# A change to a kernel

A Trainium2 kernel in Tile for eight cores. Each change is traced through the code before it is run; then its result is given, and at the end why.

## The inputs

From the reference program:

~~~python
kernel_name = 'mk_xattn_ffn_d1_seqx_r2_d8ec2c'
~~~

The reference program's inputs, by name, type and shape, before any split over the cores:

~~~text
x: bfloat16 [8, 100, 512]
ctx_1024: bfloat16 [8, 722, 512]
L0_xattn_in_proj_w: bfloat16 [1536, 512]
L0_xattn_in_proj_b: bfloat16 [1536]
L0_xattn_out_proj_w: bfloat16 [512, 512]
L0_xattn_out_proj_b: bfloat16 [512]
L0_xattn_wq: bfloat16 [512, 512]
L0_xattn_bq: bfloat16 [512]
L0_xattn_wk: bfloat16 [512, 512]
L0_xattn_bk: bfloat16 [512]
L0_xattn_wv: bfloat16 [512, 512]
L0_xattn_bv: bfloat16 [512]
L0_xattn_w1: bfloat16 [2048, 512]
L0_xattn_b1: bfloat16 [2048]
L0_xattn_w2: bfloat16 [512, 2048]
L0_xattn_b2: bfloat16 [512]
L0_xattn_g1: bfloat16 [512]
L0_xattn_be1: bfloat16 [512]
L0_xattn_g2: bfloat16 [512]
L0_xattn_be2: bfloat16 [512]
L0_xattn_g3: bfloat16 [512]
L0_xattn_be3: bfloat16 [512]
L0_ffn_Wg: bfloat16 [512, 8]
L0_ffn_w1: bfloat16 [512, 2048]
L0_ffn_w2: bfloat16 [2048, 512]
~~~

## The kernel

This version passes the check below.

~~~python
from concourse import mybir
import concourse.bass as bass
BF = mybir.dt.bfloat16
F32 = mybir.dt.float32
ACT = mybir.ActivationFunctionType
ALU = mybir.AluOpType
AX = mybir.AxisListType
T = 100
M = 722
D = 512
KD = 4
EPS = 1e-05
SCALE = 1.0 / (512.0 ** 0.5)
ALL = ("core_a", "core_b", "hbm")
GROUPS = [list(range(8))]
MB = [(b * 128, 128 if b < 5 else 82) for b in range(6)]
ROWS = [
    ("a", "in_proj_b", 12),
    ("g", "g1", 4),
    ("g", "out_proj_b", 4),
    ("b", "bv", 4),
    ("b", "be1", 4),
    ("b", "g2", 4),
    ("b", "be2", 4),
    ("c", "b1", 2),
    ("c", "b2", 4),
    ("c", "be2c", 4),
    ("c", "g3", 4),
    ("c", "be3", 4),
]
def input_shard_spec():
    return {
        "x": (ALL, None, None),
        "ctx_1024": (ALL, None, None),
        "L0_xattn_out_proj_w": (("core_a", "core_b"), None),
        "L0_xattn_wq": (None, ("core_a", "core_b")),
        "L0_xattn_wk": (None, "hbm"),
        "L0_xattn_wv": (ALL, None),
        "L0_xattn_w1": (ALL, None),
        "L0_xattn_b1": (ALL,),
        "L0_xattn_w2": (None, ALL),
    }
def kernel(tc, ins, outs):
    E = mybir.EngineType
    with (
        tc.sbuf_pool(name="sb", bufs=1) as sb,
        tc.psum_pool(name="ps", bufs=1) as ps,
        tc.manual_schedule(engines={E.PE, E.Pool, E.DVE, E.Activation, E.SP}),
    ):
        body(tc, ins, outs[0], sb, ps)
def body(tc, ins, out, sb, ps):
    nc = tc.nc
    V, S, G, PE, SP = nc.vector, nc.scalar, nc.gpsimd, nc.tensor, nc.sync
    def tile(shape, dt, name):
        return sb.tile(shape, dt, name=name)
    def acc(name):
        return (
            ps.tile([128, 512], F32, name=name + "A", tag="accA", bufs=1)[:, 0:256],
            ps.tile([128, 512], F32, name=name + "B", tag="accB", bufs=1)[:, 0:256],
        )
    def mm(name, dt=F32):
        return ps.tile([128, 512 if dt == F32 else 1024], dt, name=name, tag="mm", bufs=3)
    def pre(name, dt=F32):
        return ps.tile([128, 512 if dt == F32 else 1024], dt, name=name, tag="pre", bufs=2)
    def pair(p):
        return p[:, 0 : 2 * T].rearrange("p (a b) -> p a b", a=2)
    def W(nm):
        return ins["L0_xattn_" + nm]
    def after(dma, ins_):
        tc.add_manual_dep(dma.ins, ins_.ins.name, mybir.DependencyInfo(mybir.DependencyClass.Sync, mybir.DependencyReason.DATA), reason="dma order")
    ident = tile([128, 128], BF, "ident")
    G.memset(ident[:], 0.0)
    G.affine_select(out=ident[:], in_=ident[:], compare_op=ALU.not_equal, fill=1.0, base=0,
                    pattern=[[-1, 128]], channel_multiplier=1)
    warm = tile([128, 128], BF, "warm")
    V.memset(warm[:], 0.0)
    mhalf = tile([128, 1], F32, "mhalf")
    V.memset(mhalf[:], -0.5)
    ones1 = tile([1, T], BF, "ones1")
    V.memset(ones1[:], 1.0)
    mod4 = tile([128, 4], F32, "mod4")
    V.tensor_reduce(out=mod4[:], in_=ident[:].rearrange("p (a j) -> p j a", j=4), axis=AX.X, op=ALU.add)
    spread = tile([128, 512], BF, "spread")
    V.tensor_copy(spread[:].rearrange("p (a j) -> p a j", j=4), ident[:].unsqueeze(2).to_broadcast([128, 128, 4]))
    x_sb = tile([T, D], BF, "x_sb")
    SP.dma_start(out=x_sb[:], in_=ins["x"].rearrange("b t d -> (b t) d"))
    inw = W("in_proj_w").rearrange("(m k p) d -> m p k d", m=3, p=128)
    wq_s = tile([128, KD, D], BF, "wq_s")
    for h in range(2):
        SP.dma_start(out=wq_s[:, 2 * h : 2 * h + 2, :], in_=inw[0][:, 2 * h : 2 * h + 2, :])
    vecs, row, nrow = {}, {}, {}
    bq_x = tile([128, KD], BF, "bq_x")
    def load_vecs(grp, names, eng):
        if grp not in vecs:
            n = sum(c for g, _, c in ROWS if g == grp)
            vecs[grp], nrow[grp] = tile([128, 128], BF, "vecs" + grp), n
            G.memset(vecs[grp][:], 0.0)
            r = 0
            for g, nm, c in ROWS:
                if g == grp:
                    row[nm] = (grp, r, c)
                    r += c
        for nm in names:
            _, r, c = row[nm]
            d = eng.dma_start(out=vecs[grp][r : r + c, :], in_=W(nm.removesuffix("c")).rearrange("(r c) -> r c", c=128))
        return d
    wo_sh = tile([128, D], BF, "wo_sh")
    SP.dma_start(out=wo_sh[:], in_=W("out_proj_w")[:, :])
    wk_s = tile([128, KD, D], BF, "wk_s")
    tab = tile([1, 1], F32, "tab")
    tab_done = S.copy(tab[:], mhalf[0:1, :])
    after(load_vecs("a", ["in_proj_b"], S), tab_done)
    S.dma_start(out=wk_s[:, :, 0:256], in_=inw[1][:, :, 0:256])
    half = nc.sync.partition_id() % 2
    wv_s = tile([128, KD, 256], BF, "wv_s")
    SP.dma_start(out=wv_s[:], in_=inw[2][:, :, bass.ds(half * 256, 256)])
    SP.dma_start(out=wk_s[:, :, 256:512], in_=inw[1][:, :, 256:512])
    load_vecs("g", ["g1", "out_proj_b"], SP)
    wk_sh = tile([128, KD, 256], BF, "wk_sh")
    SP.dma_start(out=wk_sh[:], in_=W("wk").rearrange("(p k) d -> p k d", p=128))
    wq_c = tile([128, KD, 128], BF, "wq_c")
    SP.dma_start(out=wq_c[:], in_=W("wq").rearrange("(p k) d -> p k d", p=128))
    wv_sh = tile([64, D], BF, "wv_sh")
    SP.dma_start(out=wv_sh[:], in_=W("wv")[:, :])
    w1_sh = tile([128, 2, D], BF, "w1_sh")
    mem = tile([128, 6, D], BF, "mem")
    ctx = ins["ctx_1024"].rearrange("b m d -> (b m) d")
    wg = tile([128, KD, 8], BF, "wg")
    def spare(nm):
        return ps.tile([128, 512], F32, name=nm, tag="dum", bufs=1)
    dum = {"t": spare("dum0")}
    def keep(n, w=512):
        for _ in range(n):
            PE.matmul(dum["t"][:, 0:w], warm[:], warm[:, 0:1].to_broadcast([128, w]), start=True, stop=True)
    keep(6)
    mc = tile([1, 128], BF, "mc")
    ec = tile([1, 8, 128], BF, "ec")
    m1 = [tile([128, 128], BF, "m1%d" % h) for h in range(2)]
    e1 = [tile([128, 8, 128], BF, "e1%d" % h) for h in range(2)]
    m2a = tile([128, 258], BF, "m2a")
    e2a = tile([128, 8, 258], BF, "e2a")
    m2b = tile([128, 256], BF, "m2b")
    e2b = tile([128, 8, 256], BF, "e2b")
    m3 = tile([128, KD * 256], BF, "m3")
    e3 = tile([128, 8, KD * 256], BF, "e3")
    m5 = tile([128, 2], BF, "m5")
    e5 = tile([128, 8, 2], BF, "e5")
    m4 = [tile([128, D], BF, "m4%d" % h) for h in range(2)]
    e4 = [tile([128, 8, D], BF, "e4%d" % h) for h in range(2)]
    PIECES = [(0, 128), (128, 128), (256, 160), (416, 96)]
    fin = [tile([T, w], BF, "fin%d" % i) for i, (_, w) in enumerate(PIECES)]
    eo = [tile([T, 8, 256], BF, "eo%d" % i) for i in range(2)]
    pairs = {"c": (ec, mc), "1a": (e1[0], m1[0]), "1b": (e1[1], m1[1]), "2a": (e2a, m2a), "2b": (e2b, m2b), "3": (e3, m3),
             "5": (e5, m5), "4a": (e4[0], m4[0]), "4b": (e4[1], m4[1]), **{"o%d" % i: (eo[o // 256][:, :, o % 256 : o % 256 + w], fin[i]) for i, (o, w) in enumerate(PIECES)}}
    order = list(pairs)
    with tc.collective(replica_groups=GROUPS, shared_outs=[e[:] for e, _ in pairs.values()], sems=len(pairs)) as cc:
        def bcast(nm):
            dst, src = pairs[nm]
            i = order.index(nm)
            inc = cc.remote_dma_broadcast_einops(dst[:], src[:], remote_sem=cc.sems[i], repeat="R p f -> S p R f")
            cc.wait_inc(cc.sems[i], inc, acquire=[dst[:]])
        vT_f, vT_b = {}, {}
        def load_cols(grp, f32=True):
            n = nrow[grp]
            p = mm("vps" + grp, BF)
            PE.transpose(p[:, 0:n], vecs[grp][0:n, :], ident[0:n, 0:n])
            if f32:
                vT_f[grp] = tile([128, n], F32, "vTf" + grp)
                V.tensor_copy(vT_f[grp][:], p[:, 0:n])
            vT_b[grp] = tile([128, n], BF, "vTb" + grp)
            (S.copy if f32 else V.tensor_copy)(vT_b[grp][:], p[:, 0:n])
        def vT(nm, k):
            g, r, _ = row[nm]
            return vT_f[g][:, r + k : r + k + 1]
        def vB(nm, k):
            g, r, _ = row[nm]
            return vT_b[g][:, r + k : r + k + 1]
        def rows(p, nm, start, stop=False):
            g, r, _ = row[nm]
            for k in range(KD):
                PE.matmul(p(k), ident[:, r + k : r + k + 1].to_broadcast([128, T]), vecs[g][:, :],
                          start=start(k), stop=stop and k == KD - 1)
        def stat_tiles(nm, n=2):
            st = tile([T, n + 1, 6], F32, "st" + nm)
            G.memset(st[:, n, :], 0.0)
            G.memset(st[:, n, 2:3], D * EPS)
            return st, tile([T, 2], F32, "mv" + nm), tile([T, 1], F32, "rs" + nm)
        def scale_eps(t, l):
            V.tensor_scalar(out=t[0][:, 2, 2:3], in0=l, scalar1=D * EPS, scalar2=l, op0=ALU.mult, op1=ALU.mult)
        def stats_second(st, mv, rs, src, i=1):
            V.bn_stats(st[:, i, :], src)
            V.bn_aggr(mv[:], st[:].rearrange("p a b -> p (a b)"))
            G.tensor_tensor(out=rs[:], in0=mv[:, 1:2], in1=mhalf[0:T, :], op=ALU.pow)
        def stats(srcs, t):
            st, mv, rs = t
            V.bn_stats(st[:, 0, :], srcs[0])
            stats_second(st, mv, rs, srcs[1])
            return mv, rs
        def center(srcs, mv, gain, nm):
            n = tile([T, D], BF, "n" + nm)
            for h in range(2):
                c = slice(h * 256, (h + 1) * 256)
                V.scalar_tensor_tensor(out=n[:, c], in0=srcs[h], scalar=mv[:, 0:1], in1=gain[:, c], op0=ALU.subtract, op1=ALU.mult)
            return n
        def diag(rs, nm):
            dr = tile([T, T], BF, "dr" + nm)
            S.activation(out=dr[:], in_=ident[0:T, 0:T], func=ACT.Copy, scale=rs[:])
            return dr
        def scale_T(n, dr, nm, pT=None, then=None):
            dst = tile([128, KD, T], BF, "T" + nm)
            pT = pT or [mm("pT%s%d" % (nm, h)) for h in range(2)]
            for k in range(KD):
                PE.matmul(pT[k // 2][:, (k % 2) * T : (k % 2 + 1) * T], n[:, k * 128 : (k + 1) * 128], dr[:], start=True, stop=True)
            if then:
                then()
            copy2(dst, pT[0], pT[1])
            return dst
        def gain_rows(nm, dt=BF):
            p = pre("p" + nm)
            rows(lambda k: p[0:T, k * 128 : (k + 1) * 128], nm, lambda k: k == 0, True)
            t = tile([T, D], dt, "rows_" + nm)
            S.copy(t[:], p[0:T, :])
            return t
        def copy2(dst, p0, p1):
            V.tensor_copy(dst[:, 0:2, :], pair(p0))
            S.copy(dst[:, 2:4, :], pair(p1))
        def proj_T(lhs, rhs, nm, scale, bias=None):
            dst = tile([128, KD, T], BF, nm)
            for h in range(2):
                p = mm("p%s%d" % (nm, h))
                for j in range(2):
                    o = 2 * h + j
                    for k in range(KD):
                        PE.matmul(p[:, j * T : (j + 1) * T], lhs(k, o), rhs[:, k, :], start=(k == 0), stop=(k == KD - 1))
                if bias is not None:
                    V.scalar_tensor_tensor(out=dst[:, 2 * h : 2 * h + 2, :], in0=pair(p), scalar=scale,
                                           in1=bias[:, 2 * h : 2 * h + 2].unsqueeze(2).to_broadcast([128, 2, T]),
                                           op0=ALU.mult, op1=ALU.add)
                elif h == 0:
                    V.tensor_scalar(out=dst[:, 0:2, :], in0=pair(p), scalar1=scale, scalar2=None, op0=ALU.mult)
                else:
                    S.mul(dst[:, 2:4, :], pair(p), scale)
            return dst
        mv0, rs0 = stats([x_sb[:, 0:256], x_sb[:, 256:512]], stat_tiles("0"))
        G.dma_start(out=bq_x[:], in_=W("bq").rearrange("(p k) -> p k", k=KD))
        load_vecs("b", ["bv", "be1"], G)
        G.dma_start(out=w1_sh[:], in_=W("w1").rearrange("(k p) d -> p k d", p=128))
        load_vecs("b", ["g2", "be2"], G)
        wqT = tile([128, KD, D], BF, "wqT")
        def wq_T(h, i, p):
            for j in range(2):
                for kk in range(2):
                    b = 2 * i + j
                    PE.transpose(p[:, j * 256 + kk * 128 : j * 256 + kk * 128 + 128], wq_s[:, 2 * h + kk, b * 128 : (b + 1) * 128], ident[:])
            (V.tensor_copy if h == 1 else S.copy)(wqT[:, 2 * i : 2 * i + 2, h * 256 : (h + 1) * 256],
                                                  p[:, 0:512].rearrange("p (a b) -> p a b", a=2))
        t_n = tile([T, D], BF, "t_n")
        V.tensor_scalar(out=t_n[:], in0=x_sb[:], scalar1=mv0[:, 0:1], scalar2=rs0[:], op0=ALU.subtract, op1=ALU.mult)
        wq_T(0, 0, mm("pwq00", BF))
        wq_T(0, 1, mm("pwq01", BF))
        wq_T(1, 0, mm("pwq10", BF))
        tT = tile([128, KD, T], BF, "tT")
        pt = [ps.tile([128, 1024], BF, name="ptT%d" % h, tag="acc" + "AB"[h], bufs=1) for h in range(2)]
        for k in range(KD):
            PE.transpose(pt[k // 2][:, (k % 2) * T : (k % 2 + 1) * T], t_n[:, k * 128 : (k + 1) * 128], ident[0:T, 0:T])
        copy2(tT, pt[0], pt[1])
        wq_T(1, 1, pre("pwq11", BF))
        pwo = pre("pwo", BF)
        for k in range(KD):
            PE.transpose(pwo[:, k * 128 : (k + 1) * 128], wo_sh[:, k * 128 : (k + 1) * 128], ident[:])
        woT = tile([128, KD, 128], BF, "woT")
        S.copy(woT[:], pwo[:, 0:512].rearrange("p (k f) -> p k f", k=KD))
        load_cols("a")
        qT = proj_T(lambda k, o: wqT[:, k, o * 128 : (o + 1) * 128], tT, "qT", 1.0, vT_f["a"][:, 0:KD])
        pb = pre("pb")
        def b_part(b):
            for k in range(KD):
                PE.matmul(pb[:, b * 128 : (b + 1) * 128], wv_s[:, k, b * 128 : (b + 1) * 128], woT[:, k, :],
                          start=(k == 0), stop=(k == KD - 1))
        b_part(0)
        b_part(1)
        V.tensor_copy(m1[0][:], pb[:, 0:128])
        bcast("1a")
        S.copy(m1[1][:], pb[:, 128:256])
        bcast("1b")
        gT = proj_T(lambda k, o: wk_s[:, k, o * 128 : (o + 1) * 128], qT, "gT", SCALE)
        pcr = pre("pcr")
        for k in range(KD):
            PE.matmul(pcr[0:1, 0:128], vB("in_proj_b", 8 + k), woT[:, k, :], start=(k == 0), stop=(k == KD - 1))
        mc_done = S.copy(mc[:], pcr[0:1, 0:128])
        bcast("c")
        st1, st2, st3, st4 = [stat_tiles(nm, 3 if nm == "3" else 2) for nm in "1234"]
        d = SP.dma_start(out=mem[:, 0:3, :], in_=ctx[0:384, :].rearrange("(k p) d -> p k d", p=128))
        after(d, mc_done)
        load_cols("g")
        g1c = tile([128, KD], F32, "g1c")
        V.tensor_copy(g1c[:, 0:2], vT_f["g"][:, 0:2])
        V.tensor_scalar(out=g1c[:, 2:4], in0=vT_f["g"][:, 2:4], scalar1=-1.0, scalar2=None, op0=ALU.mult)
        psc = mm("psc")
        for k in range(KD):
            PE.matmul(psc[0:T, 0:T], gT[:, k, :], tT[:, k, :], start=(k == 0), stop=(k == KD - 1))
        pa = pre("pa")
        for k in range(KD):
            PE.matmul(pa[:, 0:256], wq_c[:, k, :], wk_sh[:, k, :], start=(k == 0), stop=(k == KD - 1))
        for j in range(2):
            for k in range(KD):
                PE.matmul(pa[:, 256 + j : 257 + j], wk_sh[:, k, j * 128 : (j + 1) * 128], bq_x[:, k : k + 1],
                          start=(k == 0), stop=(k == KD - 1))
        nmx = tile([T, 1], F32, "nmx")
        V.tensor_reduce(out=nmx[:], in_=psc[0:T, 0:T], axis=AX.X, op=ALU.max, negate=True)
        p_sb = tile([T, T], BF, "p_sb")
        rsum = tile([T, 1], F32, "rsum")
        S.activation(out=p_sb[:], in_=psc[0:T, 0:T], func=ACT.Exp, bias=nmx[:], accum_out=rsum[:])
        m2_done = S.copy(m2a[:], pa[:, 0:258])
        bcast("2a")
        d = SP.dma_start(out=mem[:, 3:5, :], in_=ctx[384:640, :].rearrange("(k p) d -> p k d", p=128))
        after(d, m2_done)
        SP.dma_start(out=mem[0:82, 5, :], in_=ctx[640:722, :])
        w2_sh = tile([128, KD, 256], BF, "w2_sh")
        SP.dma_start(out=w2_sh[:], in_=W("w2").rearrange("(k p) d -> p k d", p=128))
        wgl = tile([128, 32], BF, "wgl")
        SP.dma_start(out=wgl[:], in_=ins["L0_ffn_Wg"].rearrange("(p j) e -> p (j e)", p=128))
        f1 = tile([128, KD, 2048], BF, "f1")
        f1_src = ins["L0_ffn_w1"].rearrange("(k p) f -> p k f", p=128)
        SP.dma_start(out=f1[:, 0:2, 0:256], in_=f1_src[:, 0:2, 0:256])
        load_vecs("c", ["b1", "b2", "be2c", "g3", "be3"], G)
        ptn = pre("ptn")
        PE.matmul(ptn[0:T, :], ident[0:T, 0:T], t_n[:], start=True, stop=False)
        ppt = mm("ppt", BF)
        PE.transpose(ppt[0:T, 0:T], p_sb[:], ident[0:T, 0:T])
        rows(lambda k: ptn[0:T, k * 128 : (k + 1) * 128], "out_proj_b", lambda k: False)
        pT = tile([T, T], BF, "pT")
        V.tensor_copy(pT[:], ppt[0:T, 0:T])
        dl = tile([T, T], BF, "dl")
        V.tensor_scalar(out=dl[:], in0=ident[0:T, 0:T], scalar1=rsum[:], scalar2=None, op0=ALU.mult)
        sT = tile([128, KD, T], BF, "sT")
        pst = [mm("psT%d" % h) for h in range(2)]
        for k in range(KD):
            PE.matmul(pst[k // 2][:, (k % 2) * T : (k % 2 + 1) * T], t_n[:, k * 128 : (k + 1) * 128], pT[:], start=True, stop=True)
        PE.matmul(ptn[0:T, :], ones1[:], ec[:, 0::2, :], start=False, stop=True)
        copy2(sT, pst[0], pst[1])
        tnb = tile([T, D], BF, "tnb")
        S.copy(tnb[:], ptn[0:T, :])
        scale_eps(st1, rsum[:])
        a_sa = acc("a_sa")
        def sa_part(h, ks):
            for k in ks:
                PE.matmul(a_sa[h][0:T, :], sT[:, k, :], e1[k % 2][:, 4 * h + k // 2 : 4 * h + 4 : 2, :],
                          start=(k == 0), stop=False)
        for h in range(2):
            sa_part(h, (0, 2))
        for h in range(2):
            sa_part(h, (1, 3))
            PE.matmul(a_sa[h][0:T, :], dl[:], tnb[:, h * 256 : (h + 1) * 256], start=False, stop=True)
        memT = tile([128, KD, M], BF, "memT")
        def mem_T(part, h):
            p = pre("pmT%d%d" % (part, h), BF)
            o0 = 384 * part
            w = (384, 338)[part]
            for j in range(2):
                for b in range(3):
                    o, n = MB[3 * part + b]
                    c = j * w + b * 128
                    PE.transpose(p[:, c : c + n], mem[0:n, 3 * part + b, (2 * h + j) * 128 : (2 * h + j + 1) * 128], ident[0:n, 0:n])
            return memT[:, 2 * h : 2 * h + 2, o0 : o0 + w], p[:, 0 : 2 * w].rearrange("p (a b) -> p a b", a=2)
        sa = [a_sa[h][0:T, :] for h in range(2)]
        mv1, rs1 = stats(sa, st1)
        pwv = mm("pwv", BF)
        for k in range(KD):
            PE.transpose(pwv[:, k * 64 : (k + 1) * 64], wv_sh[:, k * 128 : (k + 1) * 128], ident[0:64, 0:64])
        S.copy(m2b[:], pwv[:, 0:256])
        bcast("2b")
        mT00, mT01 = mem_T(0, 0), mem_T(0, 1)
        n1 = tile([T, D], BF, "n1")
        V.tensor_scalar(out=n1[:, 0:256], in0=sa[0], scalar1=mv1[:, 0:1], scalar2=None, op0=ALU.subtract)
        S.activation(out=n1[:, 256:512], in_=sa[1], func=ACT.Identity, scale=-1.0, bias=mv1[:, 0:1])
        S.copy(*mT00)
        load_cols("b", False)
        pw1 = mm("pw1", BF)
        for k in range(KD):
            for j in range(2):
                PE.transpose(pw1[:, k * 256 + j * 128 : k * 256 + j * 128 + 128], w1_sh[:, j, k * 128 : (k + 1) * 128], ident[:])
        dr1 = tile([T, T], BF, "dr1")
        V.tensor_scalar(out=dr1[:], in0=ident[0:T, 0:T], scalar1=rs1[:], scalar2=None, op0=ALU.mult)
        bqs = tile([128, KD], F32, "bqs")
        V.tensor_scalar(out=bqs[:].rearrange("p (a b) -> p a b", a=2), in0=e2a[:, 0:2, 256:258], scalar1=SCALE, scalar2=None, op0=ALU.mult)
        x1T = tile([128, KD, T], BF, "T1")
        pT1 = [ps.tile([128, 512], F32, name="pT1%d" % h, tag="acc" + "AB"[h], bufs=1) for h in range(2)]
        for k in range(KD):
            PE.matmul(pT1[k // 3][:, (k % 3) * T : (k % 3 + 1) * T], n1[:, k * 128 : (k + 1) * 128], dr1[:], start=True, stop=True)
        V.tensor_tensor(out=x1T[:, 0:3, :], in0=pT1[0][:, 0 : 3 * T].rearrange("p (a b) -> p a b", a=3),
                        in1=g1c[:, 0:3].unsqueeze(2).to_broadcast([128, 3, T]), op=ALU.mult)
        S.activation(out=x1T[:, 3, :], in_=pT1[1][:, 0:T], func=ACT.Copy, scale=g1c[:, 3:4])
        prc = spare("prc")
        for o in range(KD):
            for k in range(KD):
                PE.matmul(prc[:, o : o + 1], e2a[:, 2 * k + o // 2, (o % 2) * 128 : (o % 2) * 128 + 128], vB("be1", k),
                          start=(k == 0), stop=(k == KD - 1))
        mT10 = mem_T(1, 0)
        rcs = tile([128, KD], F32, "rcs")
        V.scalar_tensor_tensor(out=rcs[:], in0=prc[:, 0:KD], scalar=SCALE, in1=bqs[:], op0=ALU.mult, op1=ALU.add)
        V.tensor_copy(*mT01)
        S.copy(m3[:], pw1[:])
        bcast("3")
        pr = spare("pr")
        cT = proj_T(lambda k, o: e2a[:, 2 * k + o // 2, (o % 2) * 128 : (o % 2) * 128 + 128], x1T, "cT", SCALE, rcs)
        mT11 = mem_T(1, 1)
        V.tensor_copy(*mT10)
        S.copy(*mT11)
        CH = [(0, 384), (384, 338)]
        mx = tile([T, 2], F32, "mx")
        nmx = tile([T, 2], F32, "nmx_c")
        pe = tile([T, M], BF, "pe")
        sm = tile([T, 2], F32, "sm")
        pcs = [mm("pcs%d" % c) for c in range(2)]
        def scores(c):
            o, n = CH[c]
            for k in range(KD):
                PE.matmul(pcs[c][0:T, 0:n], cT[:, k, :], memT[:, k, o : o + n], start=(k == 0), stop=(k == KD - 1))
        scores(0)
        scores(1)
        def w2_T(hh, p):
            for j in range(2):
                for kk in range(2):
                    k = 2 * hh + kk
                    c = j * 256 + kk * 128
                    PE.transpose(p[:, c : c + 128], w2_sh[:, k, j * 128 : (j + 1) * 128], ident[:])
            return p
        pw20 = w2_T(0, ps.tile([128, 1024], BF, name="pw20", tag="accA", bufs=1))
        pb1 = pre("pb1")
        for j in range(2):
            for k in range(KD):
                PE.matmul(pb1[:, j : j + 1], m3[:, k * 256 + j * 128 : k * 256 + j * 128 + 128], vB("be2", k),
                          start=(k == 0), stop=False)
            r = row["b1"][1]
            PE.matmul(pb1[:, j : j + 1], vecs["c"][:, :], ident[:, r + j : r + j + 1], start=False, stop=True)
        rows(lambda k: pr[0:T, k * 128 : (k + 1) * 128], "bv", lambda k: k == 0)
        rows(lambda k: pr[0:T, k * 128 : (k + 1) * 128], "be1", lambda k: False)
        for k in range(KD):
            PE.matmul(pr[0:T, k * 128 : (k + 1) * 128], x1T[:, k, :], ident[:, :], start=False, stop=(k == KD - 1))
        V.tensor_reduce(out=nmx[:, 0:1], in_=pcs[0][0:T, 0:384], axis=AX.X, op=ALU.max, negate=True)
        S.activation(out=pe[:, 0:384], in_=pcs[0][0:T, 0:384], func=ACT.Exp, bias=nmx[:, 0:1], accum_out=sm[:, 0:1])
        V.tensor_reduce(out=mx[:, 0:1], in_=pcs[1][0:T, 0:338], axis=AX.X, op=ALU.max, negate=True)
        V.tensor_tensor(out=nmx[:, 1:2], in0=nmx[:, 0:1], in1=mx[:, 0:1], op=ALU.min)
        V.tensor_copy(m5[:], pb1[:, 0:2])
        bcast("5")
        a0 = tile([T, 1], F32, "a0")
        S.activation(out=a0[:], in_=nmx[:, 0:1], func=ACT.Exp, bias=nmx[:, 1:2], scale=-1.0)
        S.activation(out=pe[:, 384:722], in_=pcs[1][0:T, 0:338], func=ACT.Exp, bias=nmx[:, 1:2], accum_out=sm[:, 1:2])
        da = tile([T, T], BF, "da")
        V.tensor_scalar(out=da[:], in0=ident[0:T, 0:T], scalar1=a0[:], scalar2=None, op0=ALU.mult)
        g2r = tile([T, D], BF, "rows_g2")
        pg2 = pre("pg2")
        rows(lambda k: pg2[0:T, k * 128 : (k + 1) * 128], "g2", lambda k: k == 0, True)
        peT = tile([128, 6, T], BF, "peT")
        ppe = [mm("ppe0"), mm("ppe1", BF), pre("ppe2")]
        V.tensor_copy(m4[0][:], pw20[:, 0:512])
        bcast("4a")
        for b in range(6):
            o, n = MB[b]
            i, j = (0, b) if b < 2 else (2, 0) if b == 2 else (1, b - 3)
            if b < 3:
                PE.matmul(ppe[i][:, j * T : (j + 1) * T], pe[:, o : o + n], da[:], start=True, stop=True)
            else:
                PE.transpose(ppe[i][0:n, j * T : (j + 1) * T], pe[:, o : o + n], ident[0:T, 0:T])
        V.tensor_copy(peT[:, 0:2, :], pair(ppe[0]))
        S.copy(peT[:, 2, :], ppe[2][:, 0:T])
        V.tensor_copy(peT[:, 3:5, :], pair(ppe[1]))
        V.tensor_copy(peT[0:82, 5, :], ppe[1][0:82, 2 * T : 3 * T])
        S.copy(g2r[:], pg2[0:T, :])
        rb = tile([T, D], BF, "rb")
        S.copy(rb[:], pr[0:T, :])
        dum["t"] = spare("dum1")
        f2 = tile([128, 16, D], BF, "f2")
        f2_src = ins["L0_ffn_w2"].rearrange("(k p) f -> p k f", p=128)
        a_ca = acc("a_ca")
        uT = tile([128, KD, T], BF, "uT")
        put = [mm("puT%d" % h) for h in range(2)]
        def u_part(h, bs):
            for j in range(2):
                d = 2 * h + j
                for b in bs:
                    o, n = MB[b]
                    PE.matmul(put[h][:, j * T : (j + 1) * T], mem[0:n, b, d * 128 : (d + 1) * 128], peT[0:n, b, :],
                              start=(j == 0 and b == 0), stop=(j == 1 and b == 5))
        u_part(0, (0, 1, 2))
        u_part(0, (3, 4, 5))
        u_part(1, (0, 1, 2))
        u_part(1, (3, 4, 5))
        copy2(uT, put[0], put[1])
        l2 = tile([T, 1], F32, "l2")
        V.scalar_tensor_tensor(out=l2[:], in0=sm[:, 0:1], scalar=a0[:], in1=sm[:, 1:2], op0=ALU.mult, op1=ALU.add)
        dl2 = tile([T, T], BF, "dl2")
        V.tensor_scalar(out=dl2[:], in0=ident[0:T, 0:T], scalar1=l2[:], scalar2=None, op0=ALU.mult)
        scale_eps(st2, l2[:])
        def ca_part(h, ks):
            for k in ks:
                PE.matmul(a_ca[h][0:T, :], uT[:, k, :], e2b[:, 4 * h : 4 * h + 4, k * 64 : (k + 1) * 64], start=(k == 0),
                          stop=False)
        for h in range(2):
            ca_part(h, (0, 1))
        for h in range(2):
            ca_part(h, (2, 3))
            PE.matmul(a_ca[h][0:T, :], dl2[:], rb[:, h * 256 : (h + 1) * 256], start=False, stop=True)
        ca = [a_ca[h][0:T, :] for h in range(2)]
        mv2, rs2 = stats(ca, st2)
        n2 = center(ca, mv2, g2r, "2")
        b1c = tile([128, 16], F32, "b1c")
        pw21 = w2_T(1, mm("pw21", BF))
        S.copy(m4[1][:], pw21[:, 0:512])
        bcast("4b")
        gb3 = tile([T, D], F32, "rows_g3")
        pg3 = pre("pg3")
        rows(lambda k: pg3[0:T, k * 128 : (k + 1) * 128], "g3", lambda k: k == 0, True)
        sg3 = tile([T, 1], F32, "sg3")
        S.activation(out=gb3[:], in_=pg3[0:T, :], func=ACT.Identity, accum_out=sg3[:])
        xb = tile([T, D], F32, "xb")
        xb16 = tile([T, D], BF, "xb16")
        px = pre("pxb")
        rows(lambda k: px[0:T, k * 128 : (k + 1) * 128], "be3", lambda k: k == 0)
        PE.matmul(px[0:T, :], ident[0:T, 0:T], x_sb[:], start=False, stop=True)
        wgp = mm("wgp")
        for k in range(KD):
            PE.matmul(wgp[:, k * 32 : (k + 1) * 32], spread[:, k * 128 : (k + 1) * 128], wgl[:],
                      start=True, stop=True)
        wgr = wgp[:, 0:128].rearrange("p (k j e) -> p k j e", k=KD, j=4)
        V.tensor_scalar(out=wg[:], in0=wgr[:, :, 0, :], scalar1=mod4[:, 0:1], scalar2=None, op0=ALU.mult)
        for j in range(1, 4):
            V.scalar_tensor_tensor(out=wg[:], in0=wgr[:, :, j, :], scalar=mod4[:, j : j + 1], in1=wg[:], op0=ALU.mult, op1=ALU.add)
        sel = tile([128, KD], BF, "sel")
        r2, r3 = row["b2"][1], row["be2c"][1]
        G.tensor_tensor(out=sel[:], in0=ident[:, r2 : r2 + KD], in1=ident[:, r3 : r3 + KD], op=ALU.add)
        a_ff = acc("a_ff")
        a_fc = pre("a_fc")
        def ff_dst(d):
            return a_ff[0][0:T, d * 128 : (d + 1) * 128] if d < 2 else (a_ff[1] if d == 2 else a_fc)[0:T, 0:128]
        keep(3)
        dr2 = diag(rs2, "2")
        def add_x2():
            PE.matmul(a_ff[0][0:T, 0:256], dr2[:], n2[:, 0:256], start=True, stop=False)
            for k in (2, 3):
                PE.matmul(ff_dst(k), dr2[:], n2[:, k * 128 : (k + 1) * 128], start=True, stop=False)
            for k in range(KD):
                PE.matmul(ff_dst(k), sel[:, k : k + 1].to_broadcast([128, T]), vecs["c"][:, :], start=False, stop=False)
        x2T = scale_T(n2, dr2, "2", None, add_x2)
        b1_done = V.tensor_copy(b1c[:].rearrange("p (a b) -> p a b", a=8), e5[:, :, :])
        for ks, fs in ((slice(2, 4), slice(0, 256)), (slice(0, 4), slice(256, 1024)), (slice(0, 4), slice(1024, 2048))):
            d = SP.dma_start(out=f1[:, ks, fs], in_=f1_src[:, ks, fs])
            after(d, b1_done)
        for h in range(2):
            for a, b in ((0, 8), (8, 16)) if h == 0 else ((0, 8), (8, 12), (12, 16)):
                SP.dma_start(out=f2[:, a:b, h * 256 : (h + 1) * 256], in_=f2_src[:, a:b, h * 256 : (h + 1) * 256])
        sxb = tile([T, 1], F32, "sxb")
        S.activation(out=xb[:], in_=px[0:T, :], func=ACT.Identity, accum_out=sxb[:])
        nxm = tile([T, 1], F32, "nxm")
        G.tensor_scalar(out=nxm[:], in0=sxb[:], scalar1=-1.0 / D, scalar2=0.0, op0=ALU.mult, op1=ALU.add)
        G.tensor_scalar(out=xb16[:], in0=xb[:], scalar1=nxm[:], scalar2=1.0, op0=ALU.add, op1=ALU.mult)
        gm3 = tile([T, 1], F32, "gm3")
        G.tensor_scalar(out=gm3[:], in0=sg3[:], scalar1=1.0 / D, scalar2=0.0, op0=ALU.mult, op1=ALU.add)
        gc3 = tile([T, D], BF, "gc3")
        G.tensor_scalar(out=gc3[:], in0=gb3[:], scalar1=gm3[:], scalar2=-1.0, op0=ALU.subtract, op1=ALU.mult)
        def ffn_up(lhs, rhs, nm, bias, hooks={}):
            h = tile([128, 16, T], BF, "h" + nm)
            for q in range(8):
                p = mm("ph%s%d" % (nm, q))
                for j in range(2):
                    f = 2 * q + j
                    for k in range(KD):
                        PE.matmul(p[:, j * T : (j + 1) * T], lhs(k, f), rhs[:, k, :], start=(k == 0), stop=(k == KD - 1))
                if bias is None:
                    S.activation(out=h[:, 2 * q : 2 * q + 2, :], in_=pair(p), func=ACT.Relu)
                else:
                    for j in range(2):
                        f = 2 * q + j
                        src = p[:, j * T : (j + 1) * T]
                        if q % 2 == 0:
                            V.tensor_scalar(out=h[:, f, :], in0=src, scalar1=bias[:, f : f + 1], scalar2=0.0, op0=ALU.add, op1=ALU.max)
                        else:
                            S.activation(out=h[:, f, :], in_=src, func=ACT.Relu, bias=bias[:, f : f + 1])
                if q in hooks:
                    hooks[q]()
            return h
        def ffn_down(h, w, nm, dst, hooks={}):
            yT = tile([128, 3, T], BF, "yT" + nm)
            def back(d):
                PE.matmul(dst(d), yT[:, d, :], ident[:, :], start=False, stop=(d > 0))
                if d in hooks:
                    hooks[d]()
            for d in range(3):
                p = mm("pd%s%d" % (nm, d))
                for f in range(16):
                    PE.matmul(p[:, 0:T], w(f, d), h[:, f, :], start=(f == 0), stop=(f == 15))
                    if d > 0 and f == 10:
                        back(d - 1)
                S.copy(yT[:, d, :], p[:, 0:T])
            for f in range(16):
                PE.matmul(dst(3), h[:, f, :], w(f, 3), start=False, stop=(f == 15))
                if f == 8:
                    back(2)
            if 3 in hooks:
                hooks[3]()
        h1 = ffn_up(lambda k, f: e3[:, f // 2, k * 256 + (f % 2) * 128 : k * 256 + (f % 2) * 128 + 128], x2T, "1", b1c)
        st, mv3, rs3 = st3
        z16 = tile([T, D], BF, "z16")
        sz = tile([T, 3], F32, "sz")
        sz2 = tile([T, 1], F32, "sz2")
        def z_part(i, o, w, src):
            V.scalar_tensor_tensor(out=z16[:, o : o + w], in0=src, scalar=1.0, in1=gb3[:, o : o + w], op0=ALU.mult, op1=ALU.mult,
                                   accum_out=sz[:, i : i + 1])
        def part_a():
            V.bn_stats(st[:, 0, :], a_ff[0][0:T, :])
            z_part(0, 0, 256, a_ff[0][0:T, :])
        def part_b():
            V.bn_stats(st[:, 1, :], ff_dst(2))
            z_part(1, 256, 128, ff_dst(2))
            G.tensor_tensor(out=sz2[:], in0=sz[:, 0:1], in1=sz[:, 1:2], op=ALU.add)
        ffn_down(h1, lambda f, d: e4[d // 2][:, f // 2, (f % 2) * 256 + (d % 2) * 128 : (f % 2) * 256 + (d % 2) * 128 + 128], "1",
                 ff_dst, {1: part_a, 2: part_b})
        pn = [mm("pn%d" % h) for h in range(2)]
        for k in range(KD):
            PE.matmul(pn[k // 2][:, (k % 2) * T : (k % 2 + 1) * T], xb16[:, k * 128 : (k + 1) * 128], ident[0:T, 0:T],
                      start=(k % 2 == 0), stop=False)
        keep(5)
        keep(1, 192)
        V.bn_stats(st[:, 2, :], ff_dst(3))
        z_part(2, 384, 128, ff_dst(3))
        V.bn_aggr(mv3[:], st[:].rearrange("p a b -> p (a b)"))
        G.tensor_tensor(out=rs3[:], in0=mv3[:, 1:2], in1=mhalf[0:T, :], op=ALU.pow)
        nzm = tile([T, 1], F32, "nzm")
        V.tensor_scalar(out=nzm[:], in0=sz[:, 2:3], scalar1=sz2[:], scalar2=-1.0 / D, op0=ALU.add, op1=ALU.mult)
        zc16 = tile([T, D], BF, "zc16")
        zn = tile([T, D], F32, "zn")
        def z_neg(c):
            V.scalar_tensor_tensor(out=zn[:, c], in0=gb3[:, c], scalar=mv3[:, 0:1], in1=z16[:, c], op0=ALU.mult, op1=ALU.subtract)
        V.tensor_scalar(out=zc16[:, 0:256], in0=gc3[:, 0:256], scalar1=mv3[:, 0:1], scalar2=nzm[:], op0=ALU.mult, op1=ALU.add)
        S.activation(out=zc16[:, 256:512], in_=gc3[:, 256:512], func=ACT.Identity, scale=mv3[:, 0:1], bias=nzm[:])
        dr3 = tile([T, T], BF, "dr3")
        V.tensor_scalar(out=dr3[:], in0=ident[0:T, 0:T], scalar1=rs3[:], scalar2=None, op0=ALU.mult)
        z_neg(slice(0, 256))
        n4T = tile([128, KD, T], BF, "n4T")
        for h in range(2):
            for src in (z16, zc16):
                for k in (2 * h, 2 * h + 1):
                    PE.matmul(pn[h][:, (k % 2) * T : (k % 2 + 1) * T], src[:, k * 128 : (k + 1) * 128], dr3[:], start=False,
                              stop=(src is zc16 and k % 2 == 1))
        copy2(n4T, pn[0], pn[1])
        keep(1)
        xn = tile([T, D], F32, "xn")
        plg = pre("plg")
        top = tile([T, 8], F32, "top")
        nm0 = tile([T, 1], F32, "nm0")
        ex = tile([T, 8], F32, "ex")
        es = tile([T, 1], F32, "es")
        s12 = tile([T, 1], F32, "s12")
        den = tile([T, 1], F32, "den")
        cw = tile([T, 1], F32, "cw")
        def hook0():
            for k in range(KD):
                PE.matmul(plg[0:T, 0:8], n4T[:, k, :], wg[:, k, :], start=(k == 0), stop=(k == KD - 1))
            V.bn_stats(st4[0][:, 0, :], xn[:, 0:256])
        def hook2():
            stats_second(*st4, xn[:, 256:512])
            V.max(top[:], plg[0:T, 0:8])
        def hook5():
            V.tensor_scalar(out=nm0[:], in0=top[:, 0:1], scalar1=st4[2][:], scalar2=-1.0, op0=ALU.mult, op1=ALU.mult)
            S.activation(out=ex[:], in_=top[:], func=ACT.Exp, bias=nm0[:], scale=st4[2][:], accum_out=es[:])
        def hook7():
            V.tensor_tensor(out=s12[:], in0=ex[:, 0:1], in1=ex[:, 1:2], op=ALU.add)
            V.scalar_tensor_tensor(out=den[:], in0=es[:], scalar=1.1920929e-07, in1=s12[:], op0=ALU.mult, op1=ALU.max)
            V.reciprocal(den[:], den[:])
            V.scalar_tensor_tensor(out=cw[:], in0=s12[:], scalar=st4[2][:], in1=den[:], op0=ALU.mult, op1=ALU.mult)
        z_neg(slice(256, 512))
        V.scalar_tensor_tensor(out=xn[:], in0=zn[:], scalar=rs3[:], in1=xb[:], op0=ALU.mult, op1=ALU.subtract)
        h2 = ffn_up(lambda k, f: f1[:, k, f * 128 : (f + 1) * 128], n4T, "2", None, {0: hook0, 2: hook2, 5: hook5, 7: hook7})
        py = [pre("py0"), pre("py1"), acc("py2")[0]]
        def yd(i):
            return py[0][0:T, i * 128 : (i + 1) * 128] if i < 2 else py[i - 1][0:T, 0 : PIECES[i][1]]
        def piece(i):
            o, w = PIECES[i]
            V.scalar_tensor_tensor(out=fin[i][:], in0=yd(i), scalar=cw[:], in1=xn[:, o : o + w], op0=ALU.mult, op1=ALU.subtract)
            bcast("o%d" % i)
            if (o + w) % 256 == 0:
                SP.dma_start(out=out.rearrange("b t d -> t b d")[:, :, o + w - 256 : o + w], in_=eo[o // 256][:])
        yT2 = tile([128, 2, T], BF, "yT2")
        def back2(d):
            PE.matmul(yd(d), yT2[:, d, :], ident[:, :], start=True, stop=True)
            piece(d)
        for d in range(2):
            p = mm("pd2%d" % d)
            for f in range(16):
                PE.matmul(p[:, 0:T], f2[:, f, d * 128 : (d + 1) * 128], h2[:, f, :], start=(f == 0), stop=(f == 15))
                if d == 1 and f == 10:
                    back2(0)
            S.copy(yT2[:, d, :], p[:, 0:T])
        for i, f0, f1_ in ((2, 0, 16), (3, 0, 16)):
            o, w = PIECES[i]
            for f in range(f0, f1_):
                PE.matmul(yd(i), h2[:, f, :], f2[:, f, o : o + w], start=(f == 0), stop=(f == 15))
                if i == 2 and f == 7:
                    back2(1)
            if f1_ == 16:
                piece(i)
~~~

## The check

Each version is built for the chip and then run in the instruction-level simulator with its race detector on. The run must end, and the outputs must be finite and agree with the reference within bounds. A version can fail by a data race, a semaphore race, a deadlock, NaN or inf, wrong values, a read of memory that it has not written, or a refusal by the build. The simulator fills memory that was never written with NaN and refuses most reads of bytes that still belong to an earlier tile. Tile gives a tile its slot at its first write; tiles of one tag take their slots in the order in which the code first writes them, while other ready work may be reordered; a deadlock over slots is found when the kernel is built. The race detector takes semaphore waits and drains, with what follows from them, as order. Queue order serves between TensorE's matmuls and transposes, except in the row-tile case below; on another engine it does not order a compute instruction's write after an earlier compute instruction's read, whatever the distance. It also counts as data races, when nothing orders them, two engines on one PSUM bank and 32-partition quadrant, reads included; two matmuls from different row tiles of one tiling mode into one bank and quadrant; and two Pool instructions in which different Q7 cores both read or both write the same 16 partitions, the cores being counted from each operand's start partition. A wait on an engine's compute instruction covers its earlier compute instructions. Most reads of SBUF or PSUM bytes last written under another tensor's name are refused, padding included.

## Change 1, to the kernel above

~~~diff
--- before.py
+++ after.py
@@ -463,10 +463,18 @@
                 PE.matmul(ppe[i][:, j * T : (j + 1) * T], pe[:, o : o + n], da[:], start=True, stop=True)
             else:
                 PE.transpose(ppe[i][0:n, j * T : (j + 1) * T], pe[:, o : o + n], ident[0:T, 0:T])
+        wgp = mm("wgp")
+        for k in range(KD):
+            PE.matmul(wgp[:, k * 32 : (k + 1) * 32], spread[:, k * 128 : (k + 1) * 128], wgl[:],
+                      start=True, stop=True)
         V.tensor_copy(peT[:, 0:2, :], pair(ppe[0]))
         S.copy(peT[:, 2, :], ppe[2][:, 0:T])
         V.tensor_copy(peT[:, 3:5, :], pair(ppe[1]))
         V.tensor_copy(peT[0:82, 5, :], ppe[1][0:82, 2 * T : 3 * T])
+        wgm = tile([128, KD, 4, 8], BF, "wgm")
+        V.tensor_tensor(out=wgm[:], in0=wgp[:, 0:128].rearrange("p (k j e) -> p k j e", k=KD, j=4),
+                        in1=mod4[:].unsqueeze(1).unsqueeze(3).to_broadcast([128, KD, 4, 8]), op=ALU.mult)
+        V.tensor_reduce(out=wg[:], in_=wgm[:].rearrange("p k j e -> p k e j"), axis=AX.X, op=ALU.add)
         S.copy(g2r[:], pg2[0:T, :])
         rb = tile([T, D], BF, "rb")
         S.copy(rb[:], pr[0:T, :])
@@ -519,14 +527,6 @@
         px = pre("pxb")
         rows(lambda k: px[0:T, k * 128 : (k + 1) * 128], "be3", lambda k: k == 0)
         PE.matmul(px[0:T, :], ident[0:T, 0:T], x_sb[:], start=False, stop=True)
-        wgp = mm("wgp")
-        for k in range(KD):
-            PE.matmul(wgp[:, k * 32 : (k + 1) * 32], spread[:, k * 128 : (k + 1) * 128], wgl[:],
-                      start=True, stop=True)
-        wgr = wgp[:, 0:128].rearrange("p (k j e) -> p k j e", k=KD, j=4)
-        V.tensor_scalar(out=wg[:], in0=wgr[:, :, 0, :], scalar1=mod4[:, 0:1], scalar2=None, op0=ALU.mult)
-        for j in range(1, 4):
-            V.scalar_tensor_tensor(out=wg[:], in0=wgr[:, :, j, :], scalar=mod4[:, j : j + 1], in1=wg[:], op0=ALU.mult, op1=ALU.add)
         sel = tile([128, KD], BF, "sel")
         r2, r3 = row["b2"][1], row["be2c"][1]
         G.tensor_tensor(out=sel[:], in0=ident[:, r2 : r2 + KD], in1=ident[:, r3 : r3 + KD], op=ALU.add)
~~~

### Trace

1. The diff, hunk by hunk.
   - Hunk 1a moves `wgp = mm("wgp")` and its four matmuls up to just after the `ppe` loop. It touches tag `mm` (3 slots), `spread`, `wgl` and columns 0:128 of one bank.
   - Hunk 1b adds SBUF tile `wgm` [128, 4, 4, 8] in BF, a `V.tensor_tensor` into it from `wgp` and `mod4`, and a `V.tensor_reduce` with `op=ALU.add` into `wg`, which is BF.
   - Hunk 2 removes the old matmuls, the `tensor_scalar` and the three `scalar_tensor_tensor` that built `wg`.

2. Slots of tag `mm`. The first writes in code order are `pcs0`, `pcs1`, `ppe0`, `ppe1`, `wgp`, `puT0`, `puT1`, `pw21`, then the two `pT2` tiles. Call the slot of `pcs0` a: then `pcs1`=b, `ppe0`=c, `ppe1`=a, `wgp`=b, `puT0`=c, `puT1`=a, `pw21`=b. (`ppe2` is a `pre` tile and takes no part.)
   Does `wgp` wait on something behind it? Slot b needs the last reader of `pcs1`, the `S.activation` writing `pe[:, 384:722]`, and the `V.tensor_reduce` before it. Both are issued earlier, and the transposes of `pe` on PE need that Exp anyway. No cycle arises.

3. Releases after `wgp`. `puT0` needs the `V.tensor_copy(peT[:, 0:2, :], ...)`, and `puT1` needs the two copies from `ppe[1]`; all three stand before the new tensor_tensor on VectorE. `pw21` needs the new tensor_tensor to have read slot b, and that depends only on the `wgp` matmuls, already issued on PE. Later tiles in the rotation shift by one slot, with their readers still ahead of them. The deadlock question ends here without a cycle.

4. Who writes the matmul operands? `spread` comes from a VectorE copy of `ident` near the start. `wgl` is written whole by the SP DMA from `L0_ffn_Wg`, queued before the `f1` load. It has 32 columns, matching `wgp[:, k * 32 : (k + 1) * 32]`. The earlier read position changes only when Tile's wait is met. All 128 columns read from `wgp` are written: k=0 gives 0:32, k=3 gives 96:128.

5. The bank of `wgp`: PE writes it, then VectorE reads it, a true dependency that Tile orders. Only one tensor input is in PSUM (`mod4` is SBUF), which satisfies the Trainium skill's PSUM page limit of one PSUM tensor input for a VectorE instruction.

6. Shapes of the tensor_tensor. `wgp` is viewed as p, k=4, j=4, e=8. `mod4[:].unsqueeze(1).unsqueeze(3)` is [128, 1, 4, 1], broadcast to [128, 4, 4, 8] with steps 0, 1, 0. That is three free dimensions; the scalar-operand page describes the layout as three 3-D patterns, and the partition travels separately as the start and channel count. It appears to fit.

7. Values. `mod4[p, j]` is 1 where p mod 4 equals j and 0 elsewhere. The `spread` matmul copies rows of `wgl` exactly. Three of the four products per sum are therefore zero, so rounding `wgm` to BF loses nothing, and `wg` equals what the removed chain gave. The values do not suffer. `wgm` costs 256 bytes per partition, small growth.

8. The reduce: `V.tensor_reduce(out=wg[:], in_=wgm[:].rearrange("p k j e -> p k e j"), axis=AX.X, op=ALU.add)`. The input is [128, 4, 8, 4], with j innermost at step 8; the output is [128, 4, 8]. Shapes agree, and `wgm` is fully written first under its own name; the RAW edge gets a Tile wait.
   What of the dtype? `wg = tile([128, KD, 8], BF, "wg")`: this is an add reduction whose output is bf16, from a bf16 input. The check names low-precision accumulation among the builder's refusals. The other add reduction, into `mod4`, writes F32, and every `accum_out` (`rsum`, `sm`, `sg3`, `sxb`, `sz`, `es`) is F32. The removed `scalar_tensor_tensor` chain wrote BF elementwise and was no reduction. No printed line permits low precision around the new reduce, so nothing closes this suspicion. That the four-term sum has a single nonzero term is a matter of data, which a dtype test would not see.

9. Remaining reads: `wg` is read in `hook0` by PE, well after the reduce, with a dependency. Removing the old block frees no wait that others used.

10. Weighing: slots, order, bank sharing and values all close. The one open fault is the bf16 output of an add reduction, met when the instruction is built and hence before any run. The forecast is a refusal by the build; the exact condition of that check is not printed, which leaves some chance of a pass.

Verdict before the run: the build refuses it (chance of passing: 17 in 100).

### Result

The version was refused by the build.

~~~text
ValueError: Not accumulating in float32! This might be a precision bug. Fix or silence `with nc.allow_low_precision(reason=...):`
~~~

## Trying a fix

Step 8 found this fault: "Not accumulating in float32!" concerns the added `V.tensor_reduce` with `out=wg[:]`, whose tile is BF. The repair must sum into an F32 tile and only then round into `wg`, which stays BF because `hook0` multiplies it with the BF `n4T`.

~~~diff
--- before.py
+++ after.py
@@ -475,5 +475,7 @@
         V.tensor_tensor(out=wgm[:], in0=wgp[:, 0:128].rearrange("p (k j e) -> p k j e", k=KD, j=4),
                         in1=mod4[:].unsqueeze(1).unsqueeze(3).to_broadcast([128, KD, 4, 8]), op=ALU.mult)
-        V.tensor_reduce(out=wg[:], in_=wgm[:].rearrange("p k j e -> p k e j"), axis=AX.X, op=ALU.add)
+        wgf = tile([128, KD, 8], F32, "wgf")
+        V.tensor_reduce(out=wgf[:], in_=wgm[:].rearrange("p k j e -> p k e j"), axis=AX.X, op=ALU.add)
+        V.tensor_copy(wg[:], wgf[:])
         S.copy(g2r[:], pg2[0:T, :])
         rb = tile([T, D], BF, "rb")
~~~

The reduce now has the dtypes of the accepted reduce into `mod4`: BF in, F32 out. Each sum has one nonzero term, a BF value, so the copy into `wg` is exact. `wgf` adds 128 bytes per partition and one ordered VectorE instruction, with no new PSUM slot. The refusal may have hidden a complaint about the three free dimensions of the broadcast `mod4` operand or the stepped reduce input; that risk looks small. Chance of passing: 88 in 100.

The patched version passed the check.

The run confirms that the build accepts the reduce once its output `wgf` is F32, although `wgm` stays BF; the version was not run on a chip. The doubts about the three free dimensions are gone for the check. The patch cures the fault for the check and keeps the whole change. It is not the only repair, as "must" in the try suggests: the message also offers `nc.allow_low_precision(reason=...)`. It costs 128 bytes per partition and one more VectorE copy, which the read of `wg` in `hook0` must follow.

## Why change 1 failed

The rule comes from the message alone: an add reduction has to accumulate into float32, unless it stands under `nc.allow_low_precision(reason=...)`. The test itself is not printed, but the reduce into `mod4` reads the BF `ident`, writes F32 and builds, so a BF input is not refused. Before the change `wg` was built by `tensor_scalar` and `scalar_tensor_tensor`, elementwise steps that may write BF.

On a chip. The build refuses this version, so no program exists and nothing reaches a chip.

The trace in hindsight. The forecast was right, and by the real cause: step 8 set the dtype of `wg` beside `op=ALU.add`. Recounting the slots of tag `mm` (`wgp` in b, `puT0` in c, `puT1` in a, `pw21` in b), the 256 bytes of `wgm` and the 128 columns of `wgp` gives the same numbers. Two statements are false, though neither touches the verdict. Step 8 says that the check names low-precision accumulation among the builder's refusals; the printed check names only "a refusal by the build", and the rule is first seen in the message. Step 3 says that later tiles shift by one slot; only `puT0`, `puT1` and `pw21` do, and from the `pT2` tiles on the rotation is as it was, because `wgp` only moved ahead of those three. Step 6 rested partly on a guess, "It appears to fit", for the broadcast operand; the patched version keeps that `V.tensor_tensor` unchanged and passes, which settles it for the build. That pass also settles the slot, bank and value doubts of steps 2 to 7 for the check. Step 8 inferred from the printed dtypes that the output's dtype would be tested; the exact test is not printed.

To carry over. For any `tensor_reduce` with `ALU.add`, such as one that replaces an elementwise multiply-add chain into a BF tile, check the dtype of the output: sum into an F32 tile and round afterwards, or permit the low precision explicitly with a reason. An exact sum does not by itself spare the reduce from the refusal.
